# A change to a kernel

A Trainium2 kernel in Tile for eight cores. Each change is traced through the code before it is run; then its result is given, and at the end why.

## The inputs

From the reference program:

~~~python
kernel_name = 'mk_flamingo_gated_d1_seqx_r4_14b053'
~~~

The reference program's inputs, by name, type and shape, before any split over the cores:

~~~text
x: bfloat16 [32, 100, 256]
ctx_1024: bfloat16 [32, 361, 256]
g_xattn: bfloat16 [1]
g_ffn: bfloat16 [1]
L0_xattn_Wq: bfloat16 [256, 256]
L0_xattn_bq: bfloat16 [256]
L0_xattn_Wk: bfloat16 [256, 256]
L0_xattn_bk: bfloat16 [256]
L0_xattn_Wv: bfloat16 [256, 256]
L0_xattn_bv: bfloat16 [256]
L0_xattn_Wo: bfloat16 [256, 256]
L0_xattn_bo: bfloat16 [256]
L0_ffn_gate_weight: bfloat16 [8, 256]
L0_ffn_gate_bias: bfloat16 [8]
L0_ffn_up_weights: bfloat16 [8, 128, 256]
L0_ffn_down_weights: bfloat16 [8, 256, 128]
L0_ffn_shared_up_weight: bfloat16 [512, 256]
L0_ffn_shared_down_weight: bfloat16 [256, 512]
~~~

## The kernel

This version passes the check below.

~~~python
import numpy as np
import ml_dtypes
import concourse.tile as tile
from concourse import bass, mybir
BF = mybir.dt.bfloat16
F32 = mybir.dt.float32
ACT = mybir.ActivationFunctionType
ALU = mybir.AluOpType
AX = mybir.AxisListType
EIGHT = ("core_a", "core_b", "hbm")
GROUPS = [list(range(8))]
NB, SQ, SK, D, H = 4, 100, 361, 256, 16
KT = ((0, 121), (121, 120), (241, 120))
TT = ((0, 96), (96, 96), (192, 96), (288, 112))
def input_shard_spec():
    return {
        "x": (EIGHT, None, None),
        "ctx_1024": (EIGHT, None, None),
        "L0_ffn_up_weights": (EIGHT, None, None),
        "L0_ffn_down_weights": (EIGHT, None, None),
        "L0_ffn_shared_up_weight": (("core_a", "core_b"), "hbm"),
        "L0_ffn_shared_down_weight": ("hbm", ("core_a", "core_b")),
    }
def kernel(tc, ins, outs):
    nc = tc.nc
    out = outs[0].rearrange("b s d -> (b s) d").rearrange("(r t) d -> r t d", r=8)
    x = ins["x"].rearrange("b s d -> (b s) d")
    ctx = ins["ctx_1024"].rearrange("b s d -> (b s) d")
    ident_np = np.eye(128, dtype=np.float32).astype(ml_dtypes.bfloat16)
    p32 = np.arange(128) % 32
    mask_np = np.stack([(p32 < 16) * 0.25, (p32 >= 16) * 0.25], 1).astype(np.float32)
    ident_d = nc.inline_tensor(ident_np, name="ident_c")
    mask_d = nc.inline_tensor(mask_np, name="mask_c")
    with (
        tc.sbuf_pool(name="const", bufs=1) as cp,
        tc.sbuf_pool(name="work", bufs=2) as wp,
        tc.sbuf_pool(name="pp", bufs=3) as ppool,
        tc.psum_pool(name="scp", bufs=4) as scp,
        tc.psum_pool(name="avp", bufs=1) as avp,
        tc.psum_pool(name="gpp", bufs=3) as gpp,
    ):
        def gp(shape, dt=F32):
            return gpp.tile(shape, dt, name="gp", tag="gp")
        xall = cp.tile([128, 4, D], BF, name="xall")
        xq = cp.tile([100, 4, D], BF, name="xq")
        cg = [cp.tile([128, 3, D], BF, name=f"ctx{g}") for g in range(4)]
        wk, wq, wv, wo = (cp.tile([128, 2, D], BF, name=n) for n in ("wk", "wq", "wv", "wo"))
        ident = cp.tile([128, 128], BF, name="ident")
        mask = cp.tile([128, 2], F32, name="mask")
        bqk = cp.tile([128, 4], BF, name="bqk")
        gts = cp.tile([128, 2], BF, name="gts")
        gbias = cp.tile([128, 8], BF, name="gbias")
        wup = cp.tile([128, D], BF, name="wup")
        wdn = cp.tile([128, 2, 128], BF, name="wdn")
        wsu = cp.tile([128, 128], BF, name="wsu")
        wsd = cp.tile([128, 128], BF, name="wsd")
        gw = cp.tile([8, D], BF, name="gw")
        bvp = cp.tile([128, 2], BF, name="bvp")
        bor = cp.tile([1, D], BF, name="bor")
        def ctx_load(eng, g):
            if g < 3:
                eng.dma_start(out=cg[g][:], in_=ctx[g * 384:(g + 1) * 384, :].rearrange("(t p) d -> p t d", p=128))
            else:
                eng.dma_start(out=cg[3][:, 0:2, :], in_=ctx[1152:1408, :].rearrange("(t p) d -> p t d", p=128))
                eng.dma_start(out=cg[3][0:36, 2, :], in_=ctx[1408:1444, :])
        def w_load(eng, t, name):
            eng.dma_start(out=t[:], in_=ins[name].rearrange("(k p) d -> p k d", p=128))
        nc.sync.dma_start(out=xq[:, 0, :], in_=x[0:100, :])
        ctx_load(nc.scalar, 0)
        nc.scalar.preload_act_table_set("natural_log_exp_and_others")
        nc.sync.dma_start(out=ident[:], in_=ident_d[:, :])
        w_load(nc.sync, wk, "L0_xattn_Wk")
        w_load(nc.sync, wq, "L0_xattn_Wq")
        nc.gpsimd.dma_start(out=mask[:], in_=mask_d[:, :])
        nc.sync.dma_start(out=bqk[:, 2:4], in_=ins["L0_xattn_bk"].rearrange("(k p) -> p k", p=128))
        nc.sync.dma_start(out=bqk[:, 0:2], in_=ins["L0_xattn_bq"].rearrange("(k p) -> p k", p=128))
        w_load(nc.sync, wv, "L0_xattn_Wv")
        ctx_load(nc.sync, 1)
        nc.sync.dma_start(out=xq[:, 1:4, :], in_=x[100:400, :].rearrange("(t p) d -> p t d", p=100))
        nc.sync.dma_start(out=wup[:], in_=ins["L0_ffn_up_weights"].rearrange("e i h -> (e i) h"))
        nc.sync.dma_start(out=wdn[:], in_=ins["L0_ffn_down_weights"].rearrange("e (k p) i -> p (e k) i", p=128))
        nc.sync.dma_start(out=wsu[:], in_=ins["L0_ffn_shared_up_weight"][:, :])
        nc.sync.dma_start(out=wsd[:], in_=ins["L0_ffn_shared_down_weight"][:, :])
        ctx_load(nc.sync, 2)
        ctx_load(nc.sync, 3)
        for u in range(2):
            for c in range(2):
                r0 = c * 128 + u * 64
                nc.sync.dma_start(out=wo[c * 64:c * 64 + 64, u, :], in_=ins["L0_xattn_Wo"][r0:r0 + 64, :])
                nc.gpsimd.dma_start(out=bvp[c * 64:c * 64 + 64, u:u + 1], in_=ins["L0_xattn_bv"][r0:r0 + 64][:, None])
        nc.sync.dma_start(out=xall[:96, 0:3, :], in_=x[0:288, :].rearrange("(t p) d -> p t d", p=96))
        nc.sync.dma_start(out=xall[:112, 3, :], in_=x[288:400, :])
        nc.gpsimd.dma_start(out=bor[:], in_=ins["L0_xattn_bo"][None, :])
        nc.gpsimd.dma_start(out=gts[:, 0:1], in_=ins["g_xattn"][None, :].to_broadcast([128, 1]))
        nc.gpsimd.dma_start(out=gts[:, 1:2], in_=ins["g_ffn"][None, :].to_broadcast([128, 1]))
        nc.gpsimd.dma_start(out=gbias[:], in_=ins["L0_ffn_gate_bias"][None, :].to_broadcast([128, 8]))
        nc.gpsimd.dma_start(out=gw[:], in_=ins["L0_ffn_gate_weight"][:, :])
        ones = cp.tile([128, 2, 32], BF, name="ones")
        nc.vector.memset(ones[:], 0.0)
        nc.vector.memset(ones[:, 0, 0:16], 1.0)
        nc.vector.memset(ones[:, 1, 16:32], 1.0)
        onerow = cp.tile([1, 128], BF, name="onerow")
        nc.vector.memset(onerow[:], 1.0)
        vz = cp.tile([128, 12, 8, 64], BF, name="vz")
        vzu = vz[:].rearrange("p a h e -> p (a h e)").bitcast(mybir.dt.uint32)
        for j in range(4):
            nc.gpsimd.memset(vzu[:, j * 768:(j + 1) * 768], 0)
        epst = cp.tile([128, 1], F32, name="epst")
        nc.vector.memset(epst[:], 1e-5)
        sent = cp.tile([128, 4, 32], F32, name="sent")
        nc.gpsimd.memset(sent[:], 3.0e38)
        sfp = cp.tile([128, 4, 2, 8], F32, name="sfp")
        nc.gpsimd.memset(sfp[:], -3.0e38)
        def layernorm(src, n, dst):
            st = wp.tile([128, 6], F32, name="st", bufs=4)
            mv = wp.tile([128, 2], F32, name="mv", bufs=4)
            rs = wp.tile([128, 1], F32, name="rs", bufs=4)
            nc.vector.bn_stats(out=st[:n], in_=src)
            nc.vector.bn_aggr(out=mv[:n], in_=st[:n])
            nc.scalar.activation(rs[:n], mv[:n, 1:2], ACT.Ln, bias=epst[:n])
            nc.scalar.activation(rs[:n], rs[:n], ACT.Exp, scale=-0.5)
            nc.vector.tensor_scalar(out=dst, in0=src, scalar1=mv[:n, 0:1], scalar2=rs[:n], op0=ALU.subtract, op1=ALU.mult)
        tg = cp.tile([128, 2], F32, name="tg")
        xnT = cp.tile([128, 2, 400], BF, name="xnT")
        xns = [cp.tile([128, D], BF, name=f"xn{i}") for i in range(4)]
        qb = cp.tile([128, 2, 2, 400], BF, name="qb")
        def ln1_t(i):
            ps = gp([128, 2, 128], BF)
            for k in range(2):
                nc.tensor.transpose(ps[:, k, 0:100], xns[i][:100, k * 128:(k + 1) * 128], ident[:100, :100])
            nc.vector.tensor_copy(xnT[:, :, i * 100:i * 100 + 100], ps[:, :, 0:100])
        def qproj(lo, hi):
            for c in range(2):
                ps = gp([128, hi - lo])
                for k in range(2):
                    nc.tensor.matmul(ps[:], wq[:, k, c * 128:(c + 1) * 128], xnT[:, k, lo:hi], start=k == 0, stop=k == 1)
                nc.vector.scalar_tensor_tensor(
                    out=qb[:, c, :, lo:hi], in0=ps[:].unsqueeze(1).to_broadcast([128, 2, hi - lo]), scalar=bqk[:, c:c + 1],
                    in1=mask[:].unsqueeze(2).to_broadcast([128, 2, hi - lo]), op0=ALU.add, op1=ALU.mult)
        ctxT = cp.tile([128, 2, 1444], BF, name="ctxT")
        def ctx_group0():
            for k in range(2):
                ps = gp([128, 384], BF)
                for t in range(3):
                    nc.tensor.transpose(ps[:, t * 128:(t + 1) * 128], cg[0][:, t, k * 128:(k + 1) * 128], ident[:])
                if k == 0:
                    nc.vector.tensor_copy(ctxT[:, k, 0:384], ps[:])
                else:
                    nc.scalar.copy(ctxT[:, k, 0:384], ps[:])
        def ctx_group(g):
            w = 384 if g < 3 else 292
            ps = gp([128, 2, 384], BF)
            for t in range(3):
                n = min(128, w - t * 128)
                for k in range(2):
                    nc.tensor.transpose(ps[:, k, t * 128:t * 128 + n], cg[g][:n, t, k * 128:(k + 1) * 128], ident[:n, :n])
            nc.vector.tensor_copy(ctxT[:, :, g * 384:g * 384 + w], ps[:, :, 0:w])
        kT = cp.tile([128, 2, 1444], BF, name="kT")
        def kproj(b, c):
            if True:
                ps = gp([128, SK])
                for k in range(2):
                    nc.tensor.matmul(ps[:], wk[:, k, c * 128:(c + 1) * 128], ctxT[:, k, b * SK:(b + 1) * SK], start=k == 0, stop=k == 1)
                if c == 0 or b == 0:
                    nc.scalar.activation(kT[:, c, b * SK:(b + 1) * SK], ps[:], ACT.Identity, bias=bqk[:, 2 + c:3 + c])
                else:
                    nc.vector.tensor_scalar(out=kT[:, c, b * SK:(b + 1) * SK], in0=ps[:], scalar1=bqk[:, 2 + c:3 + c], scalar2=None, op0=ALU.add)
        def vproj(b, js):
            if True:
                ps = gp([128, len(js), D])
                for jj, j in enumerate(js):
                    k0, kn = KT[j]
                    for k in range(2):
                        nc.tensor.matmul(ps[:kn, jj, :], ctxT[:, k, b * SK + k0:b * SK + k0 + kn], wv[:, k, :], start=k == 0, stop=k == 1)
                kn = KT[js[0]][1]
                src = ps[:kn].rearrange("p j (h a d) -> p (j h) a d", h=8, a=2)
                dst = vz[:kn, b * 3 + js[0]:b * 3 + js[0] + len(js)].rearrange("p j h e -> p (j h) e")
                base = dst[:, :, 0:16]
                dst4 = bass.AP(tensor=base.tensor, offset=base.offset, ap=[base.ap[0], base.ap[1], [48, 2], base.ap[2]])
                nc.vector.tensor_copy(dst4, src)
        attnT = cp.tile([128, 2, 400], BF, name="attnT")
        live = {}
        def scores(m):
            b, j = m // 3, m % 3
            k0, kn = KT[j]
            scs = [scp.tile([128, 512], F32, name="sc") for _ in range(4)]
            p = ppool.tile([128, 4, 400], BF, name="p")
            for c in range(2):
                for i in range(4):
                    r = 32 * i
                    nc.tensor.matmul(
                        scs[i][:kn, c * 200:(c + 1) * 200],
                        kT[r:r + 32, c, b * SK + k0:b * SK + k0 + kn],
                        qb[r:r + 32, c, :, b * SQ:(b + 1) * SQ],
                        start=True, stop=True)
            for i in range(4):
                nc.scalar.activation(p[:kn, i], scs[i][:kn, 0:400], ACT.Exp)
            live[m] = p
        def avstep(m):
            b, j = m // 3, m % 3
            kn = KT[j][1]
            p = live.pop(m)
            if j == 0:
                live["av"] = avp.tile([128, 512], F32, name="av")
            av = live["av"]
            for u in range(2):
                for z in range(2):
                    for ab in range(2):
                        for c in range(2):
                            for i in range(2):
                                q = 32 * (2 * c + i)
                                o = av[q:q + 32, z * 256 + u * 100:z * 256 + u * 100 + 100]
                                w = vz[:kn, b * 3 + j, c * 4 + 2 * u + i, ab * 32:ab * 32 + 32] if z == 0 else ones[:kn, ab, :]
                                nc.tensor.matmul(o, w, p[:kn, 2 * u + i, c * 200 + ab * 100:c * 200 + ab * 100 + 100],
                                                 start=(j == 0 and u == 0 and z == 0 and ab == 0),
                                                 stop=(j == 2 and ab == 1), skip_group_check=True)
            if j == 2:
                lz = wp.tile([128, 200], F32, name="lz")
                rz = wp.tile([128, 200], F32, name="rz")
                nc.scalar.activation(lz[:], av[:, 256:456], ACT.Ln)
                nc.scalar.activation(rz[:], lz[:], ACT.Exp, scale=-1.0)
                nc.vector.tensor_tensor(out=attnT[:, :, b * SQ:(b + 1) * SQ], in0=av[:, 0:200].rearrange("p (u q) -> p u q", u=2),
                                        in1=rz[:].rearrange("p (u q) -> p u q", u=2), op=ALU.mult)
        fmine = cp.tile([128, 768], BF, name="fmine")
        fall = cp.tile([128, 8, 768], BF, name="fall")
        gT = cp.tile([128, 2, 8], BF, name="gT")
        bias = cp.tile([128, D], F32, name="bias")
        xb = cp.tile([128, 4, D], F32, name="xb")
        def ffn_weights():
            ps = gp([128, 768], BF)
            for k in range(2):
                nc.tensor.transpose(ps[:, k * 128:(k + 1) * 128], wup[:, k * 128:(k + 1) * 128], ident[:])
                nc.tensor.transpose(ps[:, 384 + k * 128:384 + (k + 1) * 128], wdn[:, k, :], ident[:])
            nc.tensor.transpose(ps[:, 256:384], wsu[:], ident[:])
            nc.tensor.transpose(ps[:, 640:768], wsd[:], ident[:])
            nc.vector.tensor_copy(fmine[:], ps[:])
            with tc.collective(replica_groups=GROUPS, shared_outs=[fall[:]], sems=1) as cc:
                inc = cc.remote_dma_broadcast_einops(fall[:], fmine[:], remote_sem=cc.sems[0], repeat="R p f -> S p R f")
                cc.wait_inc(cc.sems[0], 16, acquire=[fall[:]])
        def ffn_consts():
            ps = gp([128, 2, 8], BF)
            for k in range(2):
                nc.tensor.transpose(ps[:, k, :], gw[:, k * 128:(k + 1) * 128], ident[:8, :8])
            nc.vector.tensor_copy(gT[:], ps[:])
            bvb = cp.tile([128, 2, 128], BF, name="bvb")
            nc.vector.tensor_copy(bvb[:], bvp[:].unsqueeze(2).to_broadcast([128, 2, 128]))
            ps = gp([128, D])
            for u in range(2):
                nc.tensor.matmul(ps[:], bvb[:, u, :], wo[:, u, :], start=u == 0, stop=False)
            nc.tensor.matmul(ps[:], onerow[:], bor[:], start=False, stop=True)
            nc.vector.tensor_scalar(out=bias[:], in0=ps[:], scalar1=tg[:, 0:1], scalar2=None, op0=ALU.mult)
            for i, (t0, n) in enumerate(TT):
                nc.gpsimd.tensor_tensor(out=xb[:n, i, :], in0=xall[:n, i, :], in1=bias[:n], op=ALU.add)
        mine = cp.tile([128, 4, D], BF, name="mine")
        def ffn(i):
            t0, n = TT[i]
            ps = gp([128, D])
            for u in range(2):
                nc.tensor.matmul(ps[:n], attnT[:, u, t0:t0 + n], wo[:, u, :], start=u == 0, stop=u == 1)
            x1 = wp.tile([128, D], F32, name="x1", bufs=4)
            nc.vector.scalar_tensor_tensor(out=x1[:n], in0=ps[:n], scalar=tg[:n, 0:1], in1=xb[:n, i, :], op0=ALU.mult, op1=ALU.add)
            xn = wp.tile([128, D], BF, name="xn2")
            layernorm(x1[:n], n, xn[:n])
            yield
            ps = gp([128, 2, 128], BF)
            for k in range(2):
                nc.tensor.transpose(ps[:, k, 0:n], xn[:n, k * 128:(k + 1) * 128], ident[:n, :n])
            xT = wp.tile([128, 2, 128], BF, name="xT")
            nc.vector.tensor_copy(xT[:, :, 0:n], ps[:, :, 0:n])
            yield
            lg = gp([128, 8])
            for k in range(2):
                nc.tensor.matmul(lg[:n], xT[:, k, 0:n], gT[:, k, :], start=k == 0, stop=k == 1)
            sc = wp.tile([128, 8], F32, name="rsc")
            nc.scalar.activation(sc[:n], lg[:n], ACT.Exp, scale=-1.0)
            nc.vector.tensor_scalar(out=sc[:n], in0=sc[:n], scalar1=1.0, scalar2=None, op0=ALU.add)
            nc.vector.reciprocal(sc[:n], sc[:n])
            sf = sfp[:, i]
            nc.vector.tensor_tensor(out=sf[:n, :, 0:4], in0=sc[:n].rearrange("p (g e) -> p g e", g=2), in1=gbias[:n].rearrange("p (g e) -> p g e", g=2), op=ALU.add)
            t8 = wp.tile([128, 2, 8], F32, name="t8")
            for g in range(2):
                nc.vector.max(out=t8[:n, g, :], in_=sf[:n, g, :])
            gs = wp.tile([128, 2], F32, name="gs")
            nc.vector.tensor_tensor(out=gs[:n], in0=t8[:n, :, 0], in1=t8[:n, :, 1], op=ALU.add)
            mk = wp.tile([128, 8], F32, name="mk")
            for g in range(2):
                nc.vector.scalar_tensor_tensor(out=mk[:n, g * 4:g * 4 + 4], in0=gs[:n, 0:1].to_broadcast([n, 4]), scalar=gs[:n, 1:2],
                                               in1=sf[:n, g, 0:4], op0=ALU.is_ge if g == 0 else ALU.is_lt, op1=ALU.mult)
            m8 = sent[:, i]
            nc.vector.max(out=m8[:n, 0:8], in_=mk[:n])
            rp = wp.tile([128, 8], F32, name="rp")
            nc.vector.match_replace(out=rp[:n], in_to_replace=m8[:n].rearrange("p (a b) -> p a b", b=8)[:, :, 0:2], in_values=mk[:n], imm_value=-3.0e38)
            w8 = wp.tile([128, 8], F32, name="w8")
            ws = wp.tile([128, 1], F32, name="ws")
            nc.vector.scalar_tensor_tensor(out=w8[:n], in0=rp[:n], scalar=-3.0e38, in1=sc[:n], op0=ALU.is_equal, op1=ALU.mult, accum_out=ws[:n])
            nc.vector.tensor_scalar(out=ws[:n], in0=ws[:n], scalar1=1e-20, scalar2=0.4, op0=ALU.add, op1=ALU.mult)
            nc.vector.reciprocal(ws[:n], ws[:n])
            cw = wp.tile([128, 8], BF, name="cw")
            nc.vector.tensor_scalar(out=cw[:n], in0=w8[:n], scalar1=ws[:n], scalar2=None, op0=ALU.mult)
            rs = []
            for g in range(3):
                ps = gp([128, 4, 128])
                for e in range(4):
                    for k in range(2):
                        lw = fall[:, g * 4 + e, k * 128:(k + 1) * 128] if g < 2 else fall[:, 2 * e + k, 256:384]
                        nc.tensor.matmul(ps[:, e, 0:n], lw, xT[:, k, 0:n], start=k == 0, stop=k == 1)
                r = wp.tile([128, 4, 128], BF, name="r", bufs=6)
                nc.scalar.activation(r[:, :, 0:n], ps[:, :, 0:n], ACT.Relu)
                rr = wp.tile([128, 4, 128], BF, name="rr", bufs=6)
                eng = nc.vector if i == 3 else nc.gpsimd
                eng.tensor_tensor(out=rr[:, :, 0:n], in0=r[:, :, 0:n], in1=r[:, :, 0:n], op=ALU.mult)
                rs.append(rr)
                yield
            r2 = []
            for g in range(2):
                pc = gp([128, 4, 128])
                for e in range(4):
                    nc.tensor.matmul(pc[:, e, 0:n], cw[:n, g * 4 + e:g * 4 + e + 1].to_broadcast([n, 128]), ident[:n, :n], start=True, stop=True)
                t = wp.tile([128, 4, 128], BF, name="r2", bufs=4)
                nc.vector.tensor_tensor(out=t[:, :, 0:n], in0=rs[g][:, :, 0:n], in1=pc[:, :, 0:n], op=ALU.mult)
                r2.append(t)
            r2.append(rs[2])
            yield
            ps = gp([128, D])
            for gi, g in enumerate((2, 0, 1)):
                if gi == 1:
                    yield
                for e in range(4):
                    rw_ = fall[:, g * 4 + e, 384:640] if g < 2 else fall[:, 2 * e:2 * e + 2, 640:768]
                    nc.tensor.matmul(ps[:n], r2[g][:, e, 0:n], rw_, start=(gi == 0 and e == 0), stop=(gi == 2 and e == 3))
            nc.vector.scalar_tensor_tensor(out=mine[:n, i, :], in0=ps[:n], scalar=tg[:n, 1:2], in1=x1[:n], op0=ALU.mult, op1=ALU.add)
            yield
        gens = [ffn(i) for i in range(4)]
        F = lambda i: lambda: next(gens[i])
        C = lambda g: lambda: ctx_group(g)
        K = lambda b: lambda: (kproj(b, 0), kproj(b, 1))
        V = lambda b: lambda: (vproj(b, (0,)), vproj(b, (1, 2)))
        T = lambda i: lambda: ln1_t(i)
        W = lambda w: lambda: dmf(w)
        plan = [
            [K(1), ffn_weights, T(1), T(2), T(3)],
            [V(1), lambda: qproj(100, 400)],
            [C(2), W(512), ffn_consts],
            [K(2), W(512), F(0)],
            [V(2), W(256), F(0)],
            [F(0), C(3), F(0), F(0)],
            [K(3), F(1), F(0)],
            [V(3), F(0), F(1), F(0)],
            [F(1), F(1), F(1)],
            [W(512), F(2), F(1)],
            [F(1), F(2), F(1)],
            [F(2), F(2), F(2)],
            [F(3), W(1536), W(1024), F(3), W(256), F(3), F(2), F(3), F(3), F(2), F(2), W(1024), F(3), F(3), F(3)],
        ]
        with tc.manual_schedule(engines={mybir.EngineType.PE, mybir.EngineType.Activation, mybir.EngineType.DVE}):
            warm = cp.tile([128, 512], BF, name="warm")
            nc.vector.memset(warm[:], 0.0)
            wps = avp.tile([128, 512], F32, name="av")
            def dm(k, w=512):
                for _ in range(k):
                    nc.tensor.matmul(wps[:, 0:w], warm[:, 0:128], warm[:, 0:w], start=True, stop=True)
            dm(6)
            layernorm(xq[:, 0, :], 100, xns[0][:100])
            ctx_group0()
            ln1_t(0)
            dm(1)
            kproj(0, 0)
            kproj(0, 1)
            qproj(0, 100)
            dm(2)
            scores(0)
            vproj(0, (0,))
            vproj(0, (1, 2))
            ctx_group(1)
        with tc.manual_schedule(engines={mybir.EngineType.PE}):
            def dmf(w):
                ps = gp([128, 512])
                while w > 0:
                    k = min(w, 512)
                    nc.tensor.matmul(ps[:, 0:k], warm[:, 0:128], warm[:, 0:k], start=True, stop=True)
                    w -= k
            for i in range(1, 4):
                layernorm(xq[:, i, :], 100, xns[i][:100])
            nc.scalar.activation(tg[:], gts[:], ACT.Exp, scale=2.0)
            nc.vector.tensor_scalar(out=tg[:], in0=tg[:], scalar1=1.0, scalar2=None, op0=ALU.add)
            nc.vector.reciprocal(tg[:], tg[:])
            nc.vector.tensor_scalar(out=tg[:], in0=tg[:], scalar1=-2.0, scalar2=1.0, op0=ALU.mult, op1=ALU.add)
            for m in range(12):
                if m < 11:
                    scores(m + 1)
                avstep(m)
                for f in plan[m]:
                    f()
            for f in plan[12]:
                f()
        every = [cp.tile([128, 8, D], BF, name=f"every{i}") for i in range(4)]
        with tc.collective(replica_groups=GROUPS, shared_outs=[e[:] for e in every], sems=4) as cc:
            for i, (t0, n) in enumerate(TT):
                cc.remote_dma_broadcast_einops(every[i][:n], mine[:n, i, :], remote_sem=cc.sems[i], repeat="R p f -> S p R f")
            for i, (t0, n) in enumerate(TT):
                cc.wait_inc(cc.sems[i], 16, acquire=[every[i][:n]])
        for i, (t0, n) in enumerate(TT):
            nc.sync.dma_start(out=out[:, t0:t0 + n, :].rearrange("r p d -> p r d"), in_=every[i][:n])
~~~

## The check

Each version is built for the chip and then run in the instruction-level simulator with its race detector on. The run must end, and the outputs must be finite and agree with the reference within bounds. A version can fail by a data race, a semaphore race, a deadlock, NaN or inf, wrong values, a read of memory that it has not written, or a refusal by the build. The simulator fills memory that was never written with NaN and refuses most reads of bytes that still belong to an earlier tile. Tile gives a tile its slot at its first write; tiles of one tag take their slots in the order in which the code first writes them, while other ready work may be reordered; a deadlock over slots is found when the kernel is built. The race detector takes semaphore waits and drains, with what follows from them, as order. Queue order serves between TensorE's matmuls and transposes, except in the row-tile case below; on another engine it does not order a compute instruction's write after an earlier compute instruction's read, whatever the distance. It also counts as data races, when nothing orders them, two engines on one PSUM bank and 32-partition quadrant, reads included; two matmuls from different row tiles of one tiling mode into one bank and quadrant; and two Pool instructions in which different Q7 cores both read or both write the same 16 partitions, the cores being counted from each operand's start partition. A wait on an engine's compute instruction covers its earlier compute instructions. Most reads of SBUF or PSUM bytes last written under another tensor's name are refused, padding included.

## Change 1, to the kernel above

~~~diff
--- before.py
+++ after.py
@@ -105,6 +105,8 @@
         vzu = vz[:].rearrange("p a h e -> p (a h e)").bitcast(mybir.dt.uint32)
         for j in range(4):
             nc.gpsimd.memset(vzu[:, j * 768:(j + 1) * 768], 0)
+        one32 = cp.tile([128, 1], F32, name="one32")
+        nc.gpsimd.memset(one32[:], 1.0)
         epst = cp.tile([128, 1], F32, name="epst")
         nc.vector.memset(epst[:], 1e-5)
         sent = cp.tile([128, 4, 32], F32, name="sent")
@@ -219,8 +221,53 @@
                 rz = wp.tile([128, 200], F32, name="rz")
                 nc.scalar.activation(lz[:], av[:, 256:456], ACT.Ln)
                 nc.scalar.activation(rz[:], lz[:], ACT.Exp, scale=-1.0)
+                okm = wp.tile([128, 200], BF, name="okm")
+                cnt = wp.tile([128, 1], F32, name="cnt")
+                clip = wp.tile([128, 200], F32, name="clip")
+                nc.vector.tensor_scalar(out=clip[:], in0=lz[:], scalar1=40.0, scalar2=-40.0, op0=ALU.min, op1=ALU.max)
+                nc.vector.scalar_tensor_tensor(out=okm[:], in0=clip[:], scalar=1.0, in1=lz[:],
+                                               op0=ALU.mult, op1=ALU.is_equal, accum_out=cnt[:])
+                live["cnt"] = cnt
                 nc.vector.tensor_tensor(out=attnT[:, :, b * SQ:(b + 1) * SQ], in0=av[:, 0:200].rearrange("p (u q) -> p u q", u=2),
                                         in1=rz[:].rearrange("p (u q) -> p u q", u=2), op=ALU.mult)
+        def flag(b):
+            ps = gp([1, 1])
+            nc.tensor.matmul(ps[:], live.pop("cnt")[:], one32[:], start=True, stop=True)
+            fi = wp.tile([1, 1], mybir.dt.int32, name="fi")
+            nc.vector.tensor_copy(fi[:], ps[:])
+            live["fi"] = fi
+        def guard(b):
+            ok = nc.values_load(live.pop("fi")[:], engines=[mybir.EngineType.PE, mybir.EngineType.Activation, mybir.EngineType.DVE],
+                                min_val=0, max_val=25600)
+            with tc.If(ok < 25600):
+                exact_attention(b)
+        def exact_attention(b):
+            av = gp([128, 512])
+            qs = slice(b * SQ, (b + 1) * SQ)
+            for c in range(2):
+                for r4 in range(4):
+                    for ab in range(2):
+                        u, i = r4 // 2, r4 % 2
+                        r, q = 32 * r4, 32 * (2 * c + i)
+                        ps = gp([128, SK])
+                        nc.tensor.matmul(ps[:SQ], qb[r:r + 32, c, ab, qs], kT[r:r + 32, c, b * SK:(b + 1) * SK], start=True, stop=True)
+                        nm = wp.tile([SQ, 2], F32, name="nm")
+                        nc.vector.tensor_reduce(out=nm[:, 0:1], in_=ps[:SQ], axis=AX.X, op=ALU.max, negate=True)
+                        pe_ = wp.tile([SQ, SK], BF, name="pex")
+                        nc.scalar.activation(pe_[:], ps[:SQ], ACT.Exp, bias=nm[:, 0:1], accum_out=nm[:, 1:2])
+                        nc.vector.reciprocal(nm[:, 1:2], nm[:, 1:2])
+                        nc.vector.tensor_scalar(out=pe_[:], in0=pe_[:], scalar1=nm[:, 1:2], scalar2=None, op0=ALU.mult)
+                        pt = gp([128, 3, SQ], BF)
+                        pts = wp.tile([128, 3, SQ], BF, name="pts")
+                        for j, (k0, kn) in enumerate(KT):
+                            nc.tensor.transpose(pt[:kn, j, :], pe_[:, k0:k0 + kn], ident[:SQ, :SQ])
+                        nc.vector.tensor_copy(pts[:121, 0, :], pt[:121, 0, :])
+                        nc.vector.tensor_copy(pts[:120, 1:3, :], pt[:120, 1:3, :])
+                        for j, (k0, kn) in enumerate(KT):
+                            nc.tensor.matmul(av[q:q + 32, u * 100:u * 100 + 100], vz[:kn, b * 3 + j, c * 4 + r4, ab * 32:ab * 32 + 32],
+                                             pts[:kn, j, :], start=(u == 0 and ab == 0 and j == 0), stop=(ab == 1 and j == 2),
+                                             skip_group_check=True)
+            nc.vector.tensor_copy(attnT[:, :, qs], av[:, 0:200].rearrange("p (u q) -> p u q", u=2))
         fmine = cp.tile([128, 768], BF, name="fmine")
         fall = cp.tile([128, 8, 768], BF, name="fall")
         gT = cp.tile([128, 2, 8], BF, name="gT")
@@ -337,20 +384,22 @@
         V = lambda b: lambda: (vproj(b, (0,)), vproj(b, (1, 2)))
         T = lambda i: lambda: ln1_t(i)
         W = lambda w: lambda: dmf(w)
+        X = lambda b: lambda: flag(b)
+        G = lambda b: lambda: guard(b)
         plan = [
             [K(1), ffn_weights, T(1), T(2), T(3)],
             [V(1), lambda: qproj(100, 400)],
             [C(2), W(512), ffn_consts],
-            [K(2), W(512), F(0)],
+            [X(0), K(2), W(512), G(0), F(0)],
             [V(2), W(256), F(0)],
             [F(0), C(3), F(0), F(0)],
-            [K(3), F(1), F(0)],
+            [X(1), K(3), G(1), F(1), F(0)],
             [V(3), F(0), F(1), F(0)],
             [F(1), F(1), F(1)],
-            [W(512), F(2), F(1)],
+            [X(2), W(1024), G(2), F(2), F(1)],
             [F(1), F(2), F(1)],
             [F(2), F(2), F(2)],
-            [F(3), W(1536), W(1024), F(3), W(256), F(3), F(2), F(3), F(3), F(2), F(2), W(1024), F(3), F(3), F(3)],
+            [X(3), G(3), F(3), W(1536), W(1024), F(3), W(256), F(3), F(2), F(3), F(3), F(2), F(2), W(1024), F(3), F(3), F(3)],
         ]
         with tc.manual_schedule(engines={mybir.EngineType.PE, mybir.EngineType.Activation, mybir.EngineType.DVE}):
             warm = cp.tile([128, 512], BF, name="warm")
~~~

### Trace

**Step 1. Hunks in order.**
- Hunk 1: new const tile `one32` [128,1] F32, memset by Pool.
- Hunk 2a: `avstep` at `j == 2` gains `okm`, `cnt`, `clip` (pool `wp`, two slots each) and `live["cnt"]`, ahead of the `attnT` write.
- Hunk 2b: `flag` uses one `gp` slot and `fi` [1,1] int32. `guard` loads a register value on PE, Activation and DVE and opens `tc.If`. `exact_attention` uses `gp` tiles `av`, `ps`, `pt` and `wp` tiles `nm`, `pex`, `pts`, and rewrites columns of `attnT`.
- Hunk 3: lambdas `X` and `G`; they enter plan entries 3, 6, 9 and 12. Entry 9 also widens `W(512)` to `W(1024)`.

**Step 2. `one32`.** Its only writer is `nc.gpsimd.memset(one32[:], 1.0)` on all 128 partitions, emitted before any `flag`. The reader is the PE matmul, so Tile puts a semaphore between Pool and PE. Neighbouring Pool memsets write other tiles. The memset is in SBUF, which Pool may write.

**Step 3. Is every element of `lz` defined?** `lz` is Ln of `av[:, 256:456]`. In `avstep`, `q = 32*(2c+i)` takes 0, 32, 64, 96. For z=1, u=0 writes 256:356 and u=1 writes 356:456. The `ones[:kn, ab, :]` stationary is 32 wide: ab=0 fills rows 0..15, ab=1 rows 16..31. All 128 partitions by 200 columns therefore hold a sum of 361 exponentials. Ordinary values give Ln near 6, inside ±40.

**Step 4. The count.** `clip` is `max(min(lz,40),-40)`, which returns `lz` unchanged in F32. Then `(clip*1.0) is_equal lz` gives 1.0, and `accum_out=cnt[:]` sums 200 per partition. The accumulator is an add in the kernel's `ws` use, with the same instruction form. `cnt` is F32; only the 0/1 map `okm` is BF16. Both SBUF inputs start at partition 0, so the Vector two-quadrant hang condition in the Trainium skill's VectorE page is not met. NaN in `lz` would make the comparison false, which is the intended trigger.

**Step 5. `flag`.** The stationary is `cnt` [128,1], moving `one32` [128,1], output [1,1]: K=128, M=1, N=1, both F32. 128*200 = 25600, exact in F32. `tensor_copy(fi[:], ps[:])` reads PSUM on DVE and writes int32 25600 to SBUF. `start=True` covers the one element.

**Step 6. Does `live` hold the right entries?** `avstep(2)` sets `cnt`; plan[3] runs after `avstep(3)`, and X(0) pops it. `avstep(5)` sets it again; X(1) is in plan[6]. `avstep(8)` goes with X(2) in plan[9]. `avstep(11)` goes with X(3) in plan[12], run after the loop. Each `fi` is popped by the next G. No pop meets a missing key, and two slots of `cnt` and `fi` suffice.

**Step 7. Is the guard ahead of the consumers?** F(0) reads `attnT` columns 0:96 and starts after G(0). F(1) reads 96:192 and starts in plan[6] after G(1). F(2) reads 192:288, in plan[9] after G(2). F(3) reads 288:400, in plan[12] after G(3). All consumers follow.

**Step 8. The branch value.** `min_val=0, max_val=25600` includes 25600. `ok < 25600` is false on ordinary inputs, so the body is skipped and the plain `attnT` stands. The body uses PE, ACT and DVE only, the three engines named in `values_load`. The register load reads `fi`, whose writer is a DVE instruction that Tile tracks.

**Step 9. Is the body legal to build?** Scores: `qb[r:r+32,...]` [32,100] against `kT` [32,361], output 361*4 = 1444 bytes, under one 2048-byte bank. Operands both start at r. The max is negated into `nm[:,0:1]`, which serves as ACT bias; the sum lands in `nm[:,1:2]`, F32. Transposes take [100,kn] BF16 with a 100x100 identity and write BF16 [kn,100]. The row length is even: 200 bytes, at offsets 0, 200, 400, each a multiple of 4. The AV matmul takes `vz` [kn,32] and `pts` [kn,100], output 32 partitions at q. `pts` rows 0:121 and 0:120 are all that is read back. No operand breaks a rule.

**Step 10. Accumulation in the body.** For q=0, r4=0, ab=0, j=0 has `start`; r4=2 (u=1) writes columns 100:200 without it, where the bits were cleared, so it overwrites, then adds. The zero halves of `vz` make the two `ab` passes disjoint. This is the disjoint-column idiom the Trainium skill's PSUM page permits.

**Step 11. Slots of `gp`: three.** In the body the first writes come as ps, pt, av, ps, pt, and so on. Once `av` holds one slot, the other two serve ps and pt; ps is freed by the Exp, pt by the copies to `pts`. Does a generator hold a slot across a guard? The only held `ps` spans the yield at `gi == 1`, the seventh call. At G(1), F(0) has had five calls. At G(2), F(0) has finished all eight and F(1) has had five. At G(3), F(1) is done and F(2) has had five. None is held, so the slots do not cycle.

**Step 12. Could a skipped body lose an order?** A slot last read by ACT for `kproj` may be reassigned inside the body, and a later tile waits on the body's releases. If the entry waits sat only inside the skipped branch, a race would follow. Tile schedules the whole `If` as a unit and takes charge of all semaphores; the lines that emit those waits are left out. Equally unseen is how `tc.If` sits inside `manual_schedule`. No printed line shows a fault.

**Step 13. Space and the wait widening.** The new `wp` tags are about 2.6 KiB over one slot, near 5 KiB for two, with the kernel's tiles far below 208 KiB. `W(1024)` issues two 512-wide matmuls into one `gp` tile on one row tile, both in PE order, and nothing reads it.

**Step 14. Weighing.** Data flow, counts, operands, slots and consumers all agree. The riskiest new access is the conditional rewrite of `attnT`, closed by F coming after G in every plan entry and by `ok` equal to 25600. What remains is the builder's handling of the branch, where a race over skipped waits ranks above a refusal. The forecast is a pass.

Verdict before the run: it passes the check (chance of passing: 69 in 100).

### Result

The version passed the check.

## Why change 1 passed

A near version deadlocked:

~~~text
concourse.bass_interp.DeadlockException: Deadlock detected!
Tile av_632 (needed by I-631, BassTileConditionalBlock from kernel.py::242) is waiting for a slot of tag 'av' (without tag= or offset=, a tile's tag is its name) of pool 'avp' (bufs=1); all of that tag's slots are held by av_572.
If the tiles on a line above must be live at the same time, raise bufs= for their tag or give some of them another tag.
Core 0, ins I-923, InstMatmult from kernel.py::306 deadlocked waiting for instruction I-921, InstTensorCopy from kernel.py::270 to complete in instruction I-923
[cut]
~~~

From that version to this one:

~~~diff
--- before.py
+++ after.py
@@ -106,6 +106,4 @@
         for j in range(4):
             nc.gpsimd.memset(vzu[:, j * 768:(j + 1) * 768], 0)
-        lim = cp.tile([128, 1], F32, name="lim")
-        nc.gpsimd.memset(lim[:], 40.0)
         one32 = cp.tile([128, 1], F32, name="one32")
         nc.gpsimd.memset(one32[:], 1.0)
@@ -226,6 +224,8 @@
                 okm = wp.tile([128, 200], BF, name="okm")
                 cnt = wp.tile([128, 1], F32, name="cnt")
-                nc.vector.scalar_tensor_tensor(out=okm[:], in0=lz[:], scalar=0.0, in1=lim[:].to_broadcast([128, 200]),
-                                               op0=ALU.abs_max, op1=ALU.is_le, accum_out=cnt[:])
+                clip = wp.tile([128, 200], F32, name="clip")
+                nc.vector.tensor_scalar(out=clip[:], in0=lz[:], scalar1=40.0, scalar2=-40.0, op0=ALU.min, op1=ALU.max)
+                nc.vector.scalar_tensor_tensor(out=okm[:], in0=clip[:], scalar=1.0, in1=lz[:],
+                                               op0=ALU.mult, op1=ALU.is_equal, accum_out=cnt[:])
                 live["cnt"] = cnt
                 nc.vector.tensor_tensor(out=attnT[:, :, b * SQ:(b + 1) * SQ], in0=av[:, 0:200].rearrange("p (u q) -> p u q", u=2),
@@ -243,5 +243,5 @@
                 exact_attention(b)
         def exact_attention(b):
-            av = avp.tile([128, 512], F32, name="av")
+            av = gp([128, 512])
             qs = slice(b * SQ, (b + 1) * SQ)
             for c in range(2):
~~~

The place that could most easily break is the slot for the accumulator of `exact_attention`. Tile schedules a `tc.If` as one unit, so no instruction outside it can be interleaved to free a slot that a tile first written inside it needs.

`avp` has `bufs=1`. Its tag `av` passes from `wps` to each batch's `av`. At G(0), in `plan[3]`, `scores(4)` and `avstep(3)` have already been issued; `avstep(3)` has `j == 0`, so it has taken the only slot for batch 1. That tile is released only after `avstep(5)`, which comes after the guard in PE's manual order.

The near version wrote `av = avp.tile([128, 512], F32, name="av")` in the arm. Its message says that `av_632`, needed by a `BassTileConditionalBlock`, waits for tag `av`, all of whose slots are "held by av_572". Tiles of one tag are first written in code order, so at G(0), the first guard, the holder is batch 1's tile. The block waits for later matmuls, which stand behind the block.

Here `av = gp([128, 512])` draws on tag `gp` with three slots. The body draws `av`, `ps` and `pt` from it, and `ps` is last read by the Exp, before `pt` is first written, so three slots are enough. No FFN generator holds a `gp` tile when a guard comes.

The other differing lines, `lim` against `clip`, change how the flag is computed; the message does not concern them.

On a chip. No chip run of this version is shown, and a pass in the simulator leaves that open.

The trace in hindsight. The forecast was right. Step 11 decided it: three `gp` slots, and no generator suspended with one. It did not set this against the single `avp` slot, held across G(0) by `avstep(3)`.

Step 11's order, "the first writes come as ps, pt, av, ps, pt", is true: `av` is asked for first but first written third, and ps is already released by then.

Step 13's "about 2.6 KiB over one slot, near 5 KiB for two" holds as well. Per partition, `okm` 400, `clip` 800, `pex` 722, `pts` 600 and small tiles make about 2.5 KiB before padding and about 2.6 KiB with it; two slots are about 5 KiB. 

Step 12 rested on left-out lines. The result settles its doubts for the skipped branch; where `ok` is 25600, as Step 8 expects, the taken branch is not run.

To carry over. When a conditional block is inserted into a manually ordered Tile schedule, check each tag first written inside it for a slot that is held across the block by a tile whose last use comes later in that order.
